# A change to a kernel

A Trainium2 kernel in Tile for eight cores. Each change is traced through the code before it is run; then its result is given, and at the end why.

## The inputs

From the reference program:

~~~python
kernel_name = 'mk_metaformer_d1_conv_nchw128_r4_de9199'
_drawn_inputs = setup_float32
def setup_float32(seed: int=0):
    np.random.seed(seed)
    _w = jnp.asarray
    def _rec_inputs():
        import jax
        import jax.numpy as jnp
        _gk = jax.random.key(0)
        x = -7.109e-05 + 0.9999 * jax.random.normal(jax.random.fold_in(_gk, 1), (8, 32, 64, 64), jnp.float32)
        return x
    x = _rec_inputs()
    def _L0_conv_setup():
        import jax, jax.numpy as jnp
        import numpy as np
        HEADS = 4
        DIM_HEAD = 32
        LN_EPS = 1e-05
        key = jax.random.key(0)
        k1, k2, k3 = jax.random.split(key, 3)
        B, C, T, F = (8, 32, 64, 64)
        hidden = HEADS * DIM_HEAD
        x = jax.random.normal(k1, (B, C, T, F), dtype=jnp.float32)
        w_qkv = jax.random.normal(k2, (hidden * 3, C), dtype=jnp.float32) * (1.0 / np.sqrt(C))
        b_qkv = jnp.zeros((hidden * 3,), dtype=jnp.float32)
        w_out = jax.random.normal(k3, (C, hidden), dtype=jnp.float32) * (1.0 / np.sqrt(hidden))
        b_out = jnp.zeros((C,), dtype=jnp.float32)
        g_ln = jnp.ones((C,), dtype=jnp.float32)
        return {'x': x, 'w_qkv': w_qkv, 'b_qkv': b_qkv, 'w_out': w_out, 'b_out': b_out, 'g_ln': g_ln}
    _L0_conv_all = _L0_conv_setup()
    _L0_conv_in = {k: v for k, v in _L0_conv_all.items() if k in ('w_qkv', 'b_qkv', 'w_out', 'b_out', 'g_ln')}
    del _L0_conv_all
    def _L0_ffn_setup():
        import jax, jax.numpy as jnp
        import numpy as np
        B, N, D, C, E, K = (8, 2048, 32, 32, 8, 2)
        key = jax.random.key(0)
        k0, k1, k2 = jax.random.split(key, 3)
        x = jax.random.normal(k0, (B, N, D), dtype=jnp.float32)
        router_w = jax.random.normal(k1, (D, E), dtype=jnp.float32) * 0.05
        router_b = jnp.zeros((E,), dtype=jnp.float32)
        expert_w = jax.random.normal(k2, (E, D, C), dtype=jnp.float32) * (1.0 / np.sqrt(D))
        expert_b = jnp.zeros((E, C), dtype=jnp.float32)
        return {'x': x, 'router_w': router_w, 'router_b': router_b, 'expert_w': expert_w, 'expert_b': expert_b}
    _L0_ffn_all = _L0_ffn_setup()
    _L0_ffn_in = {k: v for k, v in _L0_ffn_all.items() if k in ('router_w', 'router_b', 'expert_w', 'expert_b')}
    del _L0_ffn_all
    return {'x': x, 'L0_conv_w_qkv': _L0_conv_in['w_qkv'], 'L0_conv_b_qkv': _L0_conv_in['b_qkv'], 'L0_conv_w_out': _L0_conv_in['w_out'], 'L0_conv_b_out': _L0_conv_in['b_out'], 'L0_conv_g_ln': _L0_conv_in['g_ln'], 'L0_ffn_router_w': _L0_ffn_in['router_w'], 'L0_ffn_router_b': _L0_ffn_in['router_b'], 'L0_ffn_expert_w': _L0_ffn_in['expert_w'], 'L0_ffn_expert_b': _L0_ffn_in['expert_b']}
def setup_float32(seed=0):
    import zlib
    import numpy as np
    out = dict(_drawn_inputs(seed))
    spreads = {'L0_conv_b_qkv': (0.0, 2.0),
     'L0_conv_b_out': (0.0, 0.1),
     'L0_conv_g_ln': (1.0, 0.2),
     'L0_ffn_router_b': (0.0, 0.1),
     'L0_ffn_expert_b': (0.0, 0.1)}
    factors = {'L0_conv_w_qkv': 8.0, 'L0_conv_w_out': 8.0}
    for name, (base, spread) in spreads.items():
        noise = np.random.default_rng([zlib.crc32(name.encode()), seed]).standard_normal(out[name].shape)
        drawn = base * np.exp(spread * noise) if base else spread * noise
        out[name] = jnp.asarray(drawn.astype(out[name].dtype))
    for name, factor in factors.items():
        out[name] = (out[name] * factor).astype(out[name].dtype)
    return out
def setup_inputs():
    return {k: jnp.asarray(v).astype(jnp.bfloat16) for k, v in setup_float32(0).items()}
~~~

## The kernel

This version passes the check below.

~~~python
import numpy as np
import ml_dtypes
import concourse.bass as bass
from concourse import mybir
from concourse.libnrt import logical_to_physical_core_id, PhysicalAddress
from concourse.replica_groups import get_dma_mask_from_physical
F32 = mybir.dt.float32
F32R = mybir.dt.float32r
BF = mybir.dt.bfloat16
I32 = mybir.dt.int32
ACT = mybir.ActivationFunctionType
ALU = mybir.AluOpType
AX = mybir.AxisListType
ENG = mybir.EngineType
LN_EXP_SET = 6
NORM2_LIMIT = 160.0
def input_shard_spec():
    return {"x": (("core_a", "core_b", "hbm"), None, None, None)}
def kernel(tc, ins, outs):
    nc = tc.nc
    x_d = ins["x"]
    wqkv, bqkv = ins["L0_conv_w_qkv"], ins["L0_conv_b_qkv"]
    wout, bout, gln = ins["L0_conv_w_out"], ins["L0_conv_b_out"], ins["L0_conv_g_ln"]
    rw, rb = ins["L0_ffn_router_w"], ins["L0_ffn_router_b"]
    ew, eb = ins["L0_ffn_expert_w"], ins["L0_ffn_expert_b"]
    out = outs[0]
    p = np.arange(128)
    eye = np.eye(128)
    bdg = (p[:, None] // 32 == p[None, :] // 32).astype(np.float64)
    cen = eye - bdg / 32.0
    gm = (p[:, None] // 32 == np.arange(4)[None, :]).astype(np.float64)
    z = np.zeros((128, 44))
    for i in range(44):
        if i % 16 >= 12:
            z[:, i] = gm[:, i % 16 - 12]
    last = (p % 32 == 31).astype(np.float64)[:, None]
    sel = np.zeros((128, 4, 128))
    for t in range(4):
        for g in range(4):
            sel[32 * g + 4 * t + p // 32, t, p] = 1.0
    coef = np.ones((128, 2, 33))
    coef[:, 0, 32], coef[:, 1, 32] = 6.0 / 38.4, 0.0
    perm = ((p[:, None] % 32) * 4 + p[:, None] // 32 == p[None, :]).astype(np.float64)
    egm = (p[:, None] // 8 == np.arange(16)[None, :]).astype(np.float64)
    consts = np.concatenate([cen, bdg / 32.0, eye, gm, z, last, coef.reshape(128, 66), egm, perm], axis=1)
    NCB = consts.shape[1]
    cb_d = nc.inline_tensor(consts.astype(ml_dtypes.bfloat16), name="cst_b")
    se_d = nc.inline_tensor(sel.reshape(128, 512).astype(ml_dtypes.bfloat16), name="cst_e")
    with tc.sbuf_pool(name="per", bufs=1) as P, tc.sbuf_pool(name="wk", bufs=3) as W, \
            tc.psum_pool(name="pa", bufs=1) as PA0, tc.psum_pool(name="pb", bufs=3) as PB, \
            tc.psum_pool(name="pc", bufs=1) as PC:
        turn = []
        def PA(shape):
            turn.append(0)
            return PA0.tile(shape, F32, name="a%d" % (len(turn) % 2))
        nc.scalar.add_instruction(mybir.InstLoadActFuncSet(
            name=nc.get_next_instruction_name(), act_func_set_id=LN_EXP_SET, ins=[], outs=[]))
        wz = P.tile([128, 512], BF, name="wz")
        nc.vector.memset(wz[:], 0.0)
        xv = x_d[:, :, :, :].rearrange("b c (g t) f -> (b g) c (t f)", g=4)
        x = P.tile([128, 1024], BF, name="x")
        cb = P.tile([128, NCB], BF, name="cb")
        nc.sync.dma_start(out=x[:, 0:512], in_=xv[:, :, 0:512])
        nc.scalar.dma_start(out=cb[:], in_=cb_d[:, :])
        wb3 = P.tile([128, 3, 33], BF, name="wb3")
        nc.sync.dma_start(out=x[:, 512:1024], in_=xv[:, :, 512:1024])
        nc.scalar.dma_start(out=wb3[:, :, 0:32], in_=wqkv[:, :].rearrange("(s p) c -> p s c", s=3))
        nc.sync.dma_start(out=wb3[:, :, 32:33], in_=bqkv[:].rearrange("(s p) -> p s", s=3).unsqueeze(2))
        won = P.tile([32, 128], BF, name="won")
        nc.sync.dma_start(out=won[:], in_=wout[:, :])
        sel = P.tile([128, 4, 128], BF, name="sel")
        nc.sync.dma_start(out=sel[:].rearrange("p a b -> p (a b)"), in_=se_d[:, :])
        cenb, bdgb, ident = (cb[:, 128 * i:128 * i + 128] for i in range(3))
        gmb, zb, lastb = cb[:, 384:388], cb[:, 388:432], cb[:, 432:433]
        coef = cb[:, 433:499].rearrange("p (s c) -> p s c", s=2)
        egmb, permb = cb[:, 499:515], cb[:, 515:643]
        bog = P.tile([128, 2], BF, name="bog")
        nc.sync.dma_start(out=bog[:, 0:1], in_=bout[:].unsqueeze(0).unsqueeze(2).to_broadcast([4, 32, 1]))
        nc.sync.dma_start(out=bog[:, 1:2], in_=gln[:].unsqueeze(0).unsqueeze(2).to_broadcast([4, 32, 1]))
        rwr = P.tile([128, 8], BF, name="rwr")
        nc.sync.dma_start(out=rwr[:], in_=rw[:, :].unsqueeze(0).to_broadcast([4, 32, 8]))
        rbt = P.tile([128, 8], BF, name="rbt")
        nc.sync.dma_start(out=rbt[:], in_=rb[:].unsqueeze(0).to_broadcast([128, 8]))
        ebr = P.tile([128, 32], BF, name="ebr")
        nc.sync.dma_start(out=ebr[:], in_=eb[:, :].unsqueeze(0).to_broadcast([16, 8, 32]))
        ewr = P.tile([128, 8, 32], BF, name="ewr")
        for g in range(4):
            nc.gpsimd.dma_start(out=ewr[32 * g:32 * g + 32, :, :], in_=ew[:, :, :].rearrange("e d c -> d e c"))
        eps1 = P.tile([128, 1], F32, name="eps1")
        nc.vector.memset(eps1[:], 1e-6)
        eps2 = P.tile([128, 1], F32, name="eps2")
        nc.vector.memset(eps2[:], 1e-5)
        onec = P.tile([128, 1], BF, name="onec")
        nc.vector.memset(onec[:], 1.0)
        xt = P.tile([128, 32, 32], BF, name="xt")
        nc.gpsimd.memset(xt[:, :, 31:32], 1.0)
        order = tc.manual_schedule(engines={ENG.PE, ENG.Activation, ENG.DVE, ENG.Pool})
        order.__enter__()
        def warm(wd, n):
            for _ in range(n):
                nc.tensor.matmul(wd, wz[:, 0:128], wz[:, 0:wd.shape[-1]], start=True, stop=True)
        wd0 = PC.tile([128, 512], F32, name="pt")
        warm(wd0[:], 5)
        xl = P.tile([128, 1024], BF, name="xl")
        wT = P.tile([128, 2, 128], BF, name="wT")
        wr = P.tile([128, 2, 4, 32], BF, name="wr")
        halves = [slice(0, 512), slice(512, 1024)]
        parts = [slice(0, 256), slice(256, 512), slice(512, 1024)]
        sq = P.tile([128, 1024], BF, name="sq")
        xcs = [PB.tile([128, 512], F32, name="b") for _ in range(3)]
        vas = [PA([128, 512]) for _ in range(2)]
        lns = [P.tile([128, q.stop - q.start], F32, name="ln1%d" % q.start) for q in parts]
        rss = [P.tile([128, q.stop - q.start], F32, name="rs1%d" % q.start) for q in parts]
        def ln_1(i):
            nc.scalar.activation(lns[i][:], vas[i][:, 0:parts[i].stop - parts[i].start], ACT.Ln, bias=eps1[:, 0:1])
        def exp_1(i):
            nc.scalar.activation(rss[i][:], lns[i][:], ACT.Exp, scale=-0.5)
        def mul_1(i):
            nc.vector.tensor_tensor(xl[:, parts[i]], xcs[i][:, 0:parts[i].stop - parts[i].start], rss[i][:], ALU.mult)
        for i in range(2):
            nc.tensor.matmul(xcs[i][:, 0:256], cenb, x[:, parts[i]], start=True, stop=True)
            nc.scalar.activation(sq[:, parts[i]], xcs[i][:, 0:256], ACT.Square)
        nc.tensor.matmul(xcs[2][:], cenb, x[:, parts[2]], start=True, stop=True)
        for i in range(2):
            nc.tensor.matmul(vas[i][:, 0:256], bdgb, sq[:, parts[i]], start=True, stop=True)
        ln_1(0)
        ln_1(1)
        exp_1(0)
        exp_1(1)
        nc.vector.tensor_copy(wr[:], wb3[:, 0:2, 0:32].unsqueeze(2).to_broadcast([128, 2, 4, 32]))
        wsq = P.tile([128, 2, 33], BF, name="wsq")
        wsf = P.tile([128, 2, 33], F32, name="wsf")
        wn2 = P.tile([128, 2], F32, name="wn2")
        bad = P.tile([128, 2], BF, name="bad")
        flag = P.tile([1, 1], I32, name="flag")
        nc.gpsimd.tensor_tensor(wsq[:], wb3[:, 0:2, :], coef, ALU.mult)
        nc.gpsimd.tensor_tensor(wsf[:], wsq[:], wb3[:, 0:2, :], ALU.mult)
        tp = PC.tile([128, 288], F32, name="pt")
        for i in range(2):
            nc.tensor.matmul(tp[:, 128 * i:128 * i + 128], wr[:, i].rearrange("p g c -> p (g c)"), ident, start=True, stop=True)
        xcb = P.tile([128, 512], BF, name="xcb")
        nc.vector.tensor_copy(xcb[:], xcs[2][:])
        nc.vector.tensor_tensor(sq[:, parts[2]], xcb[:], xcb[:], ALU.mult)
        vas.append(PA([128, 512]))
        nc.tensor.matmul(tp[:, 256:288], won[:], cenb[0:32, 0:32], start=True, stop=True)
        nc.tensor.matmul(vas[2][:], bdgb, sq[:, parts[2]], start=True, stop=True)
        ln_1(2)
        exp_1(2)
        mul_1(0)
        nc.vector.tensor_copy(wT[:].rearrange("p a b -> p (a b)"), tp[:, 0:256])
        mul_1(1)
        wom = P.tile([128, 4, 32], BF, name="wom")
        nc.vector.scalar_tensor_tensor(wom[:], tp[:, 256:288].unsqueeze(1).to_broadcast([128, 4, 32]), 32.0 ** -0.5 / 4096.0,
                                       gmb.unsqueeze(2).to_broadcast([128, 4, 32]), ALU.mult, ALU.mult)
        nc.vector.reduce_sum(wn2[:], wsf[:], AX.X)
        bqf = P.tile([128, 1], F32, name="bqf")
        nc.vector.tensor_copy(bqf[:], wb3[:, 0, 32:33])
        nc.vector.tensor_scalar(bad[:], wn2[:], NORM2_LIMIT, None, ALU.is_ge)
        wqT, wkT = wT[:, 0, :], wT[:, 1, :]
        bocg = P.tile([128, 1], F32, name="bocg")
        boc = bocg[:, 0:1]
        glf = P.tile([128, 1], F32, name="glf")
        wvr = P.tile([128, 4, 32], BF, name="wvr")
        gx = P.tile([128, 4, 33], BF, name="gx")
        nc.gpsimd.tensor_copy(gx[:, :, 32:33], lastb.unsqueeze(1).to_broadcast([128, 4, 1]))
        nc.gpsimd.tensor_tensor(wvr[:, :, 0:31], wb3[:, 2, 0:31].unsqueeze(1).to_broadcast([128, 4, 31]),
                                wb3[:, 2, 31:32].unsqueeze(1).to_broadcast([128, 4, 31]), ALU.subtract)
        nc.gpsimd.tensor_copy(wvr[:, :, 31:32], wb3[:, 2, 32:33].unsqueeze(1).to_broadcast([128, 4, 1]))
        nc.gpsimd.tensor_copy(glf[:], bog[:, 1:2])
        rww = P.tile([128, 288], BF, name="rww")
        nc.gpsimd.tensor_tensor(rww[:, 0:32].rearrange("p (g e) -> p g e", g=4), rwr[:].unsqueeze(1).to_broadcast([128, 4, 8]),
                                gmb.unsqueeze(2).to_broadcast([128, 4, 8]), ALU.mult)
        nc.gpsimd.tensor_copy(rww[:, 32:288].rearrange("p (o e) -> p o e", e=8), ewr[:].rearrange("p e o -> p o e"))
        cgr = P.tile([128, 128], F32R, name="cgr")
        nc.gpsimd.tensor_scalar(cgr[:], cenb, glf[:, 0:1], None, ALU.mult)
        gmn = P.tile([128, 4], BF, name="gmn")
        nc.gpsimd.tensor_scalar(gmn[:], gmb, 1.0 / 32.0, None, ALU.mult)
        dgr = P.tile([128, 128], F32R, name="dgr")
        nc.gpsimd.tensor_scalar(dgr[:], permb, glf[:, 0:1], None, ALU.mult)
        ebd = P.tile([128, 4, 32, 4], BF, name="ebd")
        for t in range(4):
            nc.gpsimd.tensor_tensor(ebd[:, t], ebr[:].unsqueeze(2).to_broadcast([128, 32, 4]),
                                    egmb[:, 4 * t:4 * t + 4].unsqueeze(1).to_broadcast([128, 32, 4]), ALU.mult)
        cwx = P.tile([128, 288], BF, name="cwx")
        cwl = P.tile([128, 32], BF, name="cwl")
        cwt = P.tile([128, 288], F32R, name="cwt")
        qe = P.tile([128, 4, 1024], BF, name="qe")
        qn = P.tile([128, 4, 1024], BF, name="qn")
        pts = P.tile([128, 128], BF, name="pts")
        rk = P.tile([128, 1], F32, name="rk")
        mo = P.tile([128, 32], BF, name="mo")
        def grp(g):
            return slice(32 * g, 32 * g + 32)
        def q_mm(h, g2):
            qc = PA([128, 2, 512])
            for i in range(2):
                g = 2 * g2 + i
                nc.tensor.matmul(qc[:, i, :], wqT[grp(g), :], xl[grp(g), halves[h]], start=True, stop=True)
            return qc
        def q_act(h, g2, qc):
            nc.scalar.activation(qe[:, 2 * g2:2 * g2 + 2, halves[h]], qc[:], ACT.Exp, bias=bqf[:, 0:1])
        def q_exp(h, g2):
            q_act(h, g2, q_mm(h, g2))
        def q_sums(h):
            sp = PB.tile([128, 128], F32, name="b")
            for t in range(4):
                for g in range(4):
                    nc.tensor.matmul(sp[grp(g), :], zb[:, 12 - 4 * t:44 - 4 * t],
                                     qe[:, g, 512 * h + 128 * t:512 * h + 128 * t + 128], start=t == 0, stop=t == 3)
            return sp
        def q_ln(sp):
            lq = W.tile([128, 128], F32, name="lq")
            nc.scalar.activation(lq[:], sp[:], ACT.Ln)
            return lq
        def q_recip(lq):
            rq = W.tile([128, 128], BF, name="rq")
            nc.scalar.activation(rq[:], lq[:], ACT.Exp, scale=-1.0)
            return rq
        def q_spread(rq, *gs):
            rp = [PB.tile([128, 512], F32, name="b") for _ in gs]
            for t in range(4):
                for i, g in enumerate(gs):
                    nc.tensor.matmul(rp[i][:, 128 * t:128 * t + 128], sel[grp(g), t, :], rq[grp(g), :], start=True, stop=True)
            return rp
        def q_norm(h, g, rp):
            nc.vector.tensor_tensor(qn[:, g, halves[h]], rp[:], qe[:, g, halves[h]], ALU.mult)
        def k_mm(hh, g2):
            kp = PA([128, 2, 4, 128])
            for t in range(4):
                b = 128 * (4 * hh + t)
                for i in range(2):
                    g = 2 * g2 + i
                    nc.tensor.matmul(kp[:, i, t, :], xl[grp(g), b:b + 128], wkT[grp(g), :], start=True, stop=True)
            return kp
        def k_act(kp):
            ke = W.tile([128, 2, 4, 128], BF, name="ke")
            nc.scalar.activation(ke[:], kp[:], ACT.Exp)
            return ke
        def k_sums(pt, hh, g2, ke):
            for t in range(4):
                for i in range(2):
                    j = (2 * t + i) % 4
                    end = hh == 1 and g2 == 1 and t >= 2
                    nc.tensor.matmul(pt[grp(j), 0:128], xt[:, 16 * hh + 4 * t + 2 * g2 + i, :], ke[:, i, t, :], start=False, stop=end)
        def bound_pe():
            bdp = PB.tile([1, 1], F32, name="b")
            nc.tensor.matmul(bdp[:], onec[:], bad[:, 0:1], start=True, stop=False)
            nc.tensor.matmul(bdp[:], onec[:], bad[:, 1:2], start=False, stop=True)
            nc.vector.tensor_scalar(flag[:], bdp[:], 0.0, None, ALU.is_gt)
        def shifted_attention():
            wbd = P.tile([128, 2, 4, 128], BF, name="wbd")
            for i in range(2):
                nc.vector.tensor_tensor(wbd[:, i], wT[:, i].unsqueeze(1).to_broadcast([128, 4, 128]),
                                        gmb.unsqueeze(2).to_broadcast([128, 4, 128]), ALU.mult)
            wqb, wkb = (wbd[:, i].rearrange("p g m -> p (g m)") for i in range(2))
            ones = P.tile([128, 128], BF, name="ones")
            nc.vector.memset(ones[:], 1.0)
            mk8 = P.tile([128, 8], F32, name="mk8")
            for g in range(4):
                for h in range(2):
                    kc = PB.tile([128, 512], F32, name="b")
                    nc.tensor.matmul(kc[:], wbd[:, 1, g, :], xl[:, halves[h]], start=True, stop=True)
                    nc.vector.reduce_max(mk8[:, 2 * g + h:2 * g + h + 1], kc[:], AX.X)
            mk = P.tile([128, 1], BF, name="mk")
            nc.vector.reduce_max(mk[:], mk8[:], AX.X)
            mkp = PB.tile([1, 128], F32, name="b")
            nc.tensor.matmul(mkp[:], mk[:], ident, start=True, stop=True)
            nmk = P.tile([128, 128], BF, name="nmk")
            nc.vector.memset(nmk[:], 0.0)
            nc.vector.tensor_scalar(nmk[0:1, :], mkp[:], -1.0, None, ALU.mult)
            bqp = PB.tile([1, 128], BF, name="b")
            nc.tensor.transpose(bqp[:], wb3[:, 0, 32:33], ident)
            bqr = P.tile([128, 128], BF, name="bqr")
            nc.vector.memset(bqr[:], 0.0)
            nc.vector.tensor_copy(bqr[0:1, :], bqp[:])
            mq = P.tile([128, 8, 16], BF, name="mq")
            nmq = P.tile([128, 1024], BF, name="nmq")
            nc.vector.memset(nmq[:], 0.0)
            for t in range(8):
                qp = PB.tile([128, 512], F32, name="b")
                nc.tensor.matmul(qp[:], ones[:], bqr[:].unsqueeze(1).to_broadcast([128, 4, 128]), start=True, stop=False)
                nc.tensor.matmul(qp[:], xl[:, 128 * t:128 * t + 128], wqb, start=False, stop=True)
                nc.vector.reduce_max(mq[:, t, :], qp[:].rearrange("p (a d) -> p a d", d=32), AX.X)
            for h in range(2):
                mqp = PB.tile([16, 512], BF, name="b")
                for t in range(4):
                    nc.tensor.transpose(mqp[:, 128 * t:128 * t + 128], mq[:, 4 * h + t, :], ident)
                nc.vector.tensor_scalar(nmq[0:16, halves[h]], mqp[:], -1.0, None, ALU.mult)
            for h in range(2):
                for g in range(4):
                    qc = PB.tile([128, 512], F32, name="b")
                    nc.tensor.matmul(qc[:], sel[:, g, :], nmq[:, halves[h]], start=True, stop=False)
                    nc.tensor.matmul(qc[:], wbd[:, 0, g, :], xl[:, halves[h]], start=False, stop=True)
                    nc.scalar.activation(qe[:, g, halves[h]], qc[:], ACT.Exp, bias=bqf[:, 0:1])
            rf = P.tile([128, 512], F32, name="rf")
            rq = P.tile([128, 512], BF, name="rq5")
            for h in range(2):
                sp = PB.tile([128, 512], F32, name="b")
                for g in range(4):
                    nc.tensor.matmul(sp[grp(g), :], zb[:, 12:44], qe[:, g, halves[h]], start=True, stop=True)
                nc.vector.tensor_scalar(rf[:], sp[:], 0.5, None, ALU.max)
                nc.scalar.activation(rf[:], rf[:], ACT.Ln)
                nc.scalar.activation(rq[:], rf[:], ACT.Exp, scale=-1.0)
                for g in range(4):
                    rp = PB.tile([128, 512], F32, name="b")
                    nc.tensor.matmul(rp[:], sel[grp(g), 0, :], rq[grp(g), :], start=True, stop=True)
                    nc.vector.tensor_tensor(qn[:, g, halves[h]], rp[:], qe[:, g, halves[h]], ALU.mult)
            pp = PC.tile([128, 512], F32, name="pt")
            for t in range(8):
                kp = PB.tile([128, 512], F32, name="b")
                nc.tensor.matmul(kp[:], ones[:], nmk[:].unsqueeze(1).to_broadcast([128, 4, 128]), start=True, stop=False)
                nc.tensor.matmul(kp[:], xl[:, 128 * t:128 * t + 128], wkb, start=False, stop=True)
                ke = W.tile([128, 512], BF, name="kes")
                nc.scalar.activation(ke[:], kp[:], ACT.Exp)
                nc.tensor.matmul(pp[:], xt[:, 4 * t:4 * t + 4, :].rearrange("p g c -> p (g c)"), ke[:], start=t == 0, stop=t == 7)
            for j in range(4):
                nc.vector.tensor_copy(pts[grp(j), :], pp[grp(j), 128 * j:128 * j + 128])
        def m_chain(n=0):
            mp = PB.tile([128, 512], F32, name="b")
            warm(mp[:, 256:512], n)
            for h in range(4):
                nc.tensor.matmul(mp[grp(h), 0:33], pts[:, grp(h)], gx[:, h, :], start=True, stop=True)
            nc.vector.reciprocal(rk[:], mp[:, 32:33])
            nc.vector.tensor_scalar(mo[:], mp[:, 0:32], rk[:, 0:1], None, ALU.mult)
        def attention():
            pt = PC.tile([128, 512], F32, name="pt")
            def idle(n):
                for _ in range(n):
                    nc.tensor.matmul(pt[:, 256:512], wz[:, 0:128], wz[:, 0:256], start=False, stop=False)
            nc.tensor.matmul(pt[:], wz[:, 0:128], wz[:], start=True, stop=False)
            kp = k_mm(0, 0)
            ke00 = k_act(kp)
            idle(1)
            ra, rb = q_spread(rq0, 0, 1)
            q_norm(0, 0, ra)
            q_norm(0, 1, rb)
            idle(3)
            sp = q_sums(1)
            lq1 = q_ln(sp)
            kp = k_mm(0, 1)
            ke01 = k_act(kp)
            (rc,) = q_spread(rq0, 2)
            q_norm(0, 2, rc)
            idle(1)
            kp = k_mm(1, 0)
            rq1 = q_recip(lq1)
            ke10 = k_act(kp)
            (rd,) = q_spread(rq0, 3)
            q_norm(0, 3, rd)
            k_sums(pt, 0, 0, ke00)
            kp = k_mm(1, 1)
            ke11 = k_act(kp)
            ra, rb = q_spread(rq1, 0, 1)
            q_norm(1, 0, ra)
            q_norm(1, 1, rb)
            k_sums(pt, 0, 1, ke01)
            (rc,) = q_spread(rq1, 2)
            idle(1)
            q_norm(1, 2, rc)
            k_sums(pt, 1, 0, ke10)
            idle(2)
            (rd,) = q_spread(rq1, 3)
            k_sums(pt, 1, 1, ke11)
            nc.vector.tensor_copy(pts[:], pt[:, 0:128])
            q_norm(1, 3, rd)
            m_chain(4)
        wd = PA([128, 512])
        warm(wd[:, 0:256], 9)
        q_exp(0, 0)
        wd = PB.tile([128, 256], F32, name="b")
        warm(wd[:], 2)
        mul_1(2)
        gxp = PB.tile([128, 128], F32, name="b")
        nc.tensor.matmul(gxp[:], wvr[:].rearrange("p j c -> p (j c)"), wom[:].rearrange("p h c -> p (h c)"), start=True, stop=True)
        q_exp(0, 1)
        bound_pe()
        xtp = PC.tile([128, 32, 32], BF, name="pt")
        for t in range(8):
            nc.tensor.transpose(xtp[:, 4 * t:4 * t + 4, :].rearrange("p g c -> p (g c)"), xl[:, 128 * t:128 * t + 128], ident)
        nc.vector.tensor_copy(gx[:, :, 0:32], gxp[:].rearrange("p (h c) -> p h c", h=4))
        q_exp(1, 0)
        need = nc.values_load(flag[0:1, 0:1], engines=(ENG.PE, ENG.Activation, ENG.DVE), min_val=0, max_val=1)
        nc.vector.tensor_copy(xt[:, :, 0:31], xtp[:, :, 0:31])
        cwp = PB.tile([128, 512], F32, name="b")
        warm(cwp[:, 0:256], 2)
        nc.tensor.matmul(cwp[:, 0:288], cenb, rww[:], start=True, stop=True)
        nc.tensor.matmul(cwp[:, 288:289], cenb, bog[:, 0:1], start=True, stop=True)
        nc.vector.tensor_copy(cwx[:], cwp[:, 0:288])
        nc.vector.tensor_tensor(cwl[:], cwp[:, 0:32], cwx[:, 0:32], ALU.subtract)
        nc.vector.tensor_scalar(cwt[:], cwp[:, 0:288], glf[:, 0:1], None, ALU.mult)
        nc.vector.tensor_copy(bocg[:, 0:1], cwp[:, 288:289])
        qc = q_mm(1, 1)
        sp = q_sums(0)
        lq0 = q_ln(sp)
        rq0 = q_recip(lq0)
        q_act(1, 1, qc)
        with tc.If(need, preferred_fallthrough_block=False) as cmp:
            shifted_attention()
            m_chain()
        with cmp.Else():
            attention()
        tmp = P.tile([128, 1024], F32R, name="tmp")
        gT = P.tile([128, 2, 128], BF, name="gT")
        ys = P.tile([128, 8, 1024], BF, name="ys")
        zt = P.tile([128, 8, 1024], BF, name="zt")
        G = [128, 4, 4, 8]
        class Half:
            def __init__(self, h):
                self.h, self.s = h, halves[h]
            def proj(self):
                self.op = PB.tile([128, 512], F32, name="b")
                for g in range(4):
                    nc.tensor.matmul(self.op[grp(g), :], mo[:], qn[:, g, self.s], start=True, stop=True)
            def square2(self):
                self.sq2 = W.tile([128, 512], BF, name="sq2")
                nc.scalar.activation(self.sq2[:], self.op[:], ACT.Square, bias=boc)
            def var2(self):
                self.va = PA([128, 512])
                nc.tensor.matmul(self.va[:], bdgb, self.sq2[:], start=True, stop=True)
            def ln2(self):
                self.ln = W.tile([128, 512], F32, name="ln512")
                nc.scalar.activation(self.ln[:], self.va[:], ACT.Ln, bias=eps2[:, 0:1])
            def exp2(self):
                self.rs = W.tile([128, 512], F32, name="rs512")
                nc.scalar.activation(self.rs[:], self.ln[:], ACT.Exp, scale=-0.5)
            def norm2(self):
                nc.vector.scalar_tensor_tensor(tmp[:, self.s], self.op[:], boc, self.rs[:], ALU.add, ALU.mult)
            def center(self):
                self.tc = PB.tile([128, 512], F32, name="b")
                nc.tensor.matmul(self.tc[:], cenb, x[:, self.s], start=True, stop=False)
            def center_tmp(self):
                nc.tensor.matmul(self.tc[:], cgr[:], tmp[:, self.s], start=False, stop=True)
            def square3(self):
                self.sq3 = W.tile([128, 512], BF, name="sq3")
                nc.scalar.activation(self.sq3[:], self.tc[:], ACT.Square)
            def logits_x(self):
                self.lv = PB.tile([128, 4, 36], F32, name="b") if self.h else wd[:, 0:144].rearrange("p (t c) -> p t c", t=4)
                for t in range(4):
                    c = slice(512 * self.h + 128 * t, 512 * self.h + 128 * t + 128)
                    nc.tensor.matmul(self.lv[:, t, 0:32], x[:, c], cwx[:, 0:32], start=t == 0, stop=False)
                    nc.tensor.matmul(self.lv[:, t, 0:32], x[:, c], cwl[:], start=False, stop=False)
            def logits(self):
                for t in range(4):
                    c = slice(512 * self.h + 128 * t, 512 * self.h + 128 * t + 128)
                    nc.tensor.matmul(self.lv[:, t, 0:32], tmp[:, c], cwt[:, 0:32], start=False, stop=t == 3)
            def var3(self):
                for t in range(4):
                    nc.tensor.matmul(self.lv[:, t, 32:36], self.sq3[:, 128 * t:128 * t + 128], gmn[:], start=True, stop=True)
            def dev3(self):
                l3 = W.tile([128, 4, 4], F32, name="l3")
                nc.scalar.activation(l3[:], self.lv[:, :, 32:36], ACT.Ln, bias=eps2[:, 0:1])
                self.r3 = W.tile([128, 4, 4], F32, name="r3")
                nc.scalar.activation(self.r3[:], l3[:], ACT.Exp, scale=-0.5)
            def experts_x(self, u, g2):
                y = PA([128, 2, 2, 256])
                for k in range(2):
                    for i in range(2):
                        b = 512 * self.h + 128 * (2 * u + k)
                        g = grp(2 * g2 + i)
                        nc.tensor.matmul(y[:, i, k, :], x[g, b:b + 128], cwx[g, 32:288], start=k == 0, stop=False)
                return y
            def experts(self, u, g2, y=None):
                y = y or self.experts_x(u, g2)
                for k in range(2):
                    for i in range(2):
                        b = 512 * self.h + 128 * (2 * u + k)
                        g = grp(2 * g2 + i)
                        nc.tensor.matmul(y[:, i, k, :], tmp[g, b:b + 128], cwt[g, 32:288], start=False, stop=k == 1)
                return y
            def copy(self, u, g2, y, dve=False):
                k = 4 * self.h + 2 * u
                d = ys[:, k:k + 2].rearrange("p t (g c) -> p g t c", g=4)[:, 2 * g2:2 * g2 + 2]
                if dve:
                    nc.vector.tensor_copy(d, y[:])
                else:
                    nc.scalar.copy(d, y[:])
            def scores(self):
                lr = W.tile(G, F32, name="lr")
                nc.vector.tensor_tensor(lr[:], self.lv[:, :, 0:32].rearrange("p t (g e) -> p t g e", e=8),
                                        self.r3[:].unsqueeze(3).to_broadcast(G), ALU.mult)
                self.lg = W.tile(G, F32, name="lg")
                nc.vector.tensor_tensor(self.lg[:], lr[:], rbt[:].unsqueeze(1).unsqueeze(2).to_broadcast(G), ALU.add)
            def tops(self, ts=range(4)):
                if 0 in ts:
                    self.mx = W.tile([128, 4, 4, 8], F32, name="mx")
                for t in ts:
                    for g in range(4):
                        nc.vector.max(self.mx[:, t, g, :], self.lg[:, t, g, :])
            def shifted(self):
                m1, m2 = self.mx[:, :, :, 0:1], self.mx[:, :, :, 1:2]
                self.dd = W.tile([128, 4, 4, 9], F32, name="dd")
                nc.vector.tensor_tensor(self.dd[:, :, :, 8:9], m2, m1, ALU.subtract)
                nc.vector.tensor_tensor(self.dd[:, :, :, 0:8], self.lg[:], m1.to_broadcast(G), ALU.subtract)
                self.d2 = W.tile(G, F32, name="d2")
                (nc.vector if self.h else nc.gpsimd).tensor_tensor(self.d2[:], self.lg[:], m2.to_broadcast(G), ALU.subtract)
            def exps(self):
                self.ex = W.tile([128, 4, 4, 9], F32, name="ex")
                nc.scalar.activation(self.ex[:], self.dd[:], ACT.Exp)
            def gates(self):
                dn = W.tile([128, 4, 4], F32, name="dn")
                nc.vector.tensor_scalar(dn[:], self.ex[:, :, :, 8], 1.0, None, ALU.add)
                em = W.tile(G, F32, name="em")
                nc.vector.scalar_tensor_tensor(em[:], self.d2[:], 0.0, self.ex[:, :, :, 0:8], ALU.is_ge, ALU.mult)
                nc.vector.reciprocal(dn[:], dn[:])
                dr = W.tile([128, 4, 4], F32, name="dr")
                nc.vector.tensor_tensor(dr[:], dn[:], self.r3[:], ALU.mult)
                self.gr = W.tile(G, BF, name="gr")
                nc.vector.tensor_tensor(self.gr[:], em[:], dr[:].unsqueeze(3).to_broadcast(G), ALU.mult)
                self.gt = W.tile(G, BF, name="gt")
                nc.gpsimd.tensor_tensor(self.gt[:], em[:], dn[:].unsqueeze(3).to_broadcast(G), ALU.mult)
            def times(self, t, eng):
                k = 4 * self.h + t
                eng.tensor_tensor(zt[:, k, :].rearrange("p (o g e) -> p g o e", g=4, e=8),
                                  ys[:, k, :].rearrange("p (g o e) -> p g o e", g=4, e=8),
                                  self.gr[:, t].unsqueeze(2).to_broadcast([128, 4, 32, 8]), ALU.mult)
            def turn_pe(self):
                self.gtp = PC.tile([128, 128], BF, name="pt")
                nc.tensor.transpose(self.gtp[:], self.gt[:].rearrange("p t g e -> p (t g e)"), ident)
            def turn_copy(self):
                nc.scalar.copy(gT[:, self.h], self.gtp[:])
        class Chunk:
            def __init__(self, s):
                self.s, self.w = s, s.stop - s.start
            def residual(self):
                self.bank = PB.tile([128, 512], F32, name="b")
                self.fp = self.bank[:, 0:self.w]
                nc.tensor.matmul(self.fp, permb, x[:, self.s], start=True, stop=False)
                nc.tensor.matmul(self.fp, dgr[:], tmp[:, self.s], start=False, stop=False)
            def idle(self, n):
                for _ in range(n):
                    nc.tensor.matmul(self.bank[:, 256:512], wz[:, 0:128], wz[:, 0:256], start=False, stop=False)
            def bias(self, last=False):
                for i in range(self.w // 128):
                    k = self.s.start // 128 + i
                    nc.tensor.matmul(self.fp[:, 128 * i:128 * i + 128], ebd[:, k % 4].rearrange("p c g -> p (c g)"), gT[:, k // 4],
                                     start=False, stop=last and i == self.w // 128 - 1)
            def add(self, i, last=False):
                k = self.s.start // 128 + i
                for e in range(8):
                    nc.tensor.matmul(self.fp[:, 128 * i:128 * i + 128], zt[:, k, :].rearrange("p (m e) -> p m e", e=8)[:, :, e],
                                     ident, start=False, stop=last and e == 7)
            def finish(self):
                f = own[:, self.s]
                nc.scalar.copy(f, self.fp)
                return f
        chunks = [slice(256 * i, 256 * i + 256) for i in range(4)]
        own = P.tile([128, 1024], BF, name="own")
        recv = [P.tile([128, 8, c.stop - c.start], BF, name="recv%d" % c.start) for c in chunks]
        A, B = Half(0), Half(1)
        C = [Chunk(c) for c in chunks]
        wd = PC.tile([128, 512], F32, name="pt")
        def idle(n, open=False):
            if not open:
                warm(wd[:, 256:512], n)
                return
            for _ in range(n):
                nc.tensor.matmul(wd[:, 256:512], wz[:, 0:128], wz[:, 0:256], start=False, stop=False)
        wd = PC.tile([128, 512], F32, name="pt")
        def idle(n, open=False):
            if not open:
                warm(wd[:, 256:512], n)
                return
            for _ in range(n):
                nc.tensor.matmul(wd[:, 256:512], wz[:, 0:128], wz[:, 0:256], start=False, stop=False)
        A.proj()
        A.square2()
        B.proj()
        B.square2()
        A.center()
        idle(2)
        A.var2()
        A.ln2()
        A.exp2()
        A.logits_x()
        idle(2, True)
        B.var2()
        B.ln2()
        B.exp2()
        idle(2, True)
        y00 = A.experts_x(0, 0)
        idle(2, True)
        y01 = A.experts_x(0, 1)
        A.norm2()
        A.center_tmp()
        A.experts(0, 0, y00)
        A.logits()
        A.square3()
        B.norm2()
        A.copy(0, 0, y00, True)
        B.center()
        A.var3()
        B.center_tmp()
        A.experts(0, 1, y01)
        A.dev3()
        B.square3()
        C[0].residual()
        B.logits_x()
        C[0].idle(2)
        B.logits()
        A.copy(0, 1, y01)
        B.var3()
        A.scores()
        B.dev3()
        y10 = A.experts(1, 0)
        C[0].idle(1)
        A.copy(1, 0, y10)
        A.tops()
        y11 = A.experts(1, 1)
        C[1].residual()
        C[0].idle(2)
        A.shifted()
        A.exps()
        A.copy(1, 1, y11)
        B.scores()
        B.tops(range(2))
        A.gates()
        A.times(1, nc.gpsimd)
        A.times(0, nc.vector)
        A.times(3, nc.gpsimd)
        y00 = B.experts(0, 0)
        C[2].residual()
        B.copy(0, 0, y00)
        B.tops(range(2, 4))
        B.shifted()
        y01 = B.experts(0, 1)
        C[0].idle(2)
        B.copy(0, 1, y01)
        A.turn_pe()
        y10 = B.experts(1, 0)
        C[0].add(0)
        B.exps()
        A.turn_copy()
        A.times(2, nc.vector)
        B.copy(1, 0, y10)
        B.gates()
        C[0].bias()
        C[0].add(1, True)
        y11 = B.experts(1, 1)
        C[1].bias()
        C[1].add(0)
        fin = [C[0].finish()]
        B.times(0, nc.vector)
        B.copy(1, 1, y11)
        C[3].residual()
        B.times(1, nc.vector)
        B.turn_pe()
        B.turn_copy()
        C[1].add(1, True)
        B.times(2, nc.vector)
        C[2].add(0)
        fin.append(C[1].finish())
        C[2].bias()
        C[2].add(1, True)
        B.times(3, nc.vector)
        C[3].bias()
        fin.append(C[2].finish())
        C[3].add(0)
        C[3].add(1, True)
        fin.append(C[3].finish())
        order.__exit__(None, None, None)
        pid = nc.sync.partition_id()
        with tc.collective(replica_groups=[list(range(8))], shared_outs=[r[:] for r in recv], sems=len(chunks)) as cc:
            for arm in tc.SwitchCoreId([ENG.Pool], n=128):
                rank = arm.logical % 8
                base = arm.logical - rank
                me = arm.pa.phys
                if rank:
                    to = logical_to_physical_core_id(base)
                    pa = PhysicalAddress.from_phys(to)
                    for i in range(len(chunks)):
                        cc.remote_dma(recv[i][:, rank, :], fin[i], remote_sem=cc.sems[i], pid=pa.pnc,
                                      routing_id=pa.rid, dma_engine_mask=get_dma_mask_from_physical(me, to))
                else:
                    n = sum(bin(get_dma_mask_from_physical(logical_to_physical_core_id(base + r), me)).count("1")
                            for r in range(1, 8))
                    cc.wait_entry_barrier(synchronizes=[r[:] for r in recv])
                    for i in range(len(chunks)):
                        cc.wait_inc(cc.sems[i], n, acquire=[recv[i][:]])
        ov = out[:, :, :, :].rearrange("b c t f -> b (c t f)").rearrange("b (p j) -> p b j", p=128)
        with tc.If(pid == 0):
            for i, s in enumerate(chunks):
                if i == len(chunks) - 1:
                    nc.sync.dma_start(out=ov[:, 0, 512:1024], in_=own[:, 512:1024])
                nc.sync.dma_start(out=ov[:, 1:8, s], in_=recv[i][:, 1:8, :])
                if i == 1:
                    nc.sync.dma_start(out=ov[:, 0, 0:512], in_=own[:, 0:512])
~~~

## The check

Each version is built for the chip and then run in the instruction-level simulator with its race detector on. The run must end, and the outputs must be finite and agree with the reference within bounds. A version can fail by a data race, a semaphore race, a deadlock, NaN or inf, wrong values, a read of memory that it has not written, or a refusal by the build. The simulator fills memory that was never written with NaN and refuses most reads of bytes that still belong to an earlier tile. Tile gives a tile its slot at its first write; tiles of one tag take their slots in the order in which the code first writes them, while other ready work may be reordered; a deadlock over slots is found when the kernel is built.

## Change 1, to the kernel above

~~~diff
--- before.py
+++ after.py
@@ -61,7 +61,8 @@
         x = P.tile([128, 1024], BF, name="x")
         cb = P.tile([128, NCB], BF, name="cb")
         nc.sync.dma_start(out=x[:, 0:512], in_=xv[:, :, 0:512])
-        nc.scalar.dma_start(out=cb[:], in_=cb_d[:, :])
+        nc.scalar.dma_start(out=cb[:, 0:256], in_=cb_d[:, 0:256])
+        nc.scalar.dma_start(out=cb[:, 256:NCB], in_=cb_d[:, 256:NCB])
         wb3 = P.tile([128, 3, 33], BF, name="wb3")
         nc.sync.dma_start(out=x[:, 512:1024], in_=xv[:, :, 512:1024])
         nc.scalar.dma_start(out=wb3[:, :, 0:32], in_=wqkv[:, :].rearrange("(s p) c -> p s c", s=3))
@@ -337,13 +338,13 @@
             idle(3)
             sp = q_sums(1)
             lq1 = q_ln(sp)
+            rq1 = q_recip(lq1)
             kp = k_mm(0, 1)
             ke01 = k_act(kp)
             (rc,) = q_spread(rq0, 2)
             q_norm(0, 2, rc)
             idle(1)
             kp = k_mm(1, 0)
-            rq1 = q_recip(lq1)
             ke10 = k_act(kp)
             (rd,) = q_spread(rq0, 3)
             q_norm(0, 3, rd)
@@ -358,11 +359,11 @@
             idle(1)
             q_norm(1, 2, rc)
             k_sums(pt, 1, 0, ke10)
+            (rd,) = q_spread(rq1, 3)
             idle(2)
-            (rd,) = q_spread(rq1, 3)
+            q_norm(1, 3, rd)
             k_sums(pt, 1, 1, ke11)
             nc.vector.tensor_copy(pts[:], pt[:, 0:128])
-            q_norm(1, 3, rd)
             m_chain(4)
         wd = PA([128, 512])
         warm(wd[:, 0:256], 9)
@@ -400,6 +401,7 @@
         with cmp.Else():
             attention()
         tmp = P.tile([128, 1024], F32R, name="tmp")
+        xs = P.tile([128, 1024], BF, name="xs")
         gT = P.tile([128, 2, 128], BF, name="gT")
         ys = P.tile([128, 8, 1024], BF, name="ys")
         zt = P.tile([128, 8, 1024], BF, name="zt")
@@ -430,6 +432,8 @@
                 nc.tensor.matmul(self.tc[:], cenb, x[:, self.s], start=True, stop=False)
             def center_tmp(self):
                 nc.tensor.matmul(self.tc[:], cgr[:], tmp[:, self.s], start=False, stop=True)
+            def sum(self):
+                nc.gpsimd.scalar_tensor_tensor(xs[:, self.s], tmp[:, self.s], glf[:, 0:1], x[:, self.s], ALU.mult, ALU.add)
             def square3(self):
                 self.sq3 = W.tile([128, 512], BF, name="sq3")
                 nc.scalar.activation(self.sq3[:], self.tc[:], ACT.Square)
@@ -460,11 +464,15 @@
                         nc.tensor.matmul(y[:, i, k, :], x[g, b:b + 128], cwx[g, 32:288], start=k == 0, stop=False)
                 return y
             def experts(self, u, g2, y=None):
-                y = y or self.experts_x(u, g2)
+                full = y is None
+                y = PA([128, 2, 2, 256]) if full else y
                 for k in range(2):
                     for i in range(2):
                         b = 512 * self.h + 128 * (2 * u + k)
                         g = grp(2 * g2 + i)
+                        if full:
+                            nc.tensor.matmul(y[:, i, k, :], xs[g, b:b + 128], cwx[g, 32:288], start=k == 0, stop=k == 1)
+                            continue
                         nc.tensor.matmul(y[:, i, k, :], tmp[g, b:b + 128], cwt[g, 32:288], start=False, stop=k == 1)
                 return y
             def copy(self, u, g2, y, dve=False):
@@ -578,19 +586,20 @@
         B.exp2()
         idle(2, True)
         y00 = A.experts_x(0, 0)
-        idle(2, True)
-        y01 = A.experts_x(0, 1)
+        idle(1, True)
         A.norm2()
+        A.sum()
         A.center_tmp()
         A.experts(0, 0, y00)
         A.logits()
         A.square3()
         B.norm2()
+        B.sum()
         A.copy(0, 0, y00, True)
+        A.var3()
         B.center()
-        A.var3()
         B.center_tmp()
-        A.experts(0, 1, y01)
+        y01 = A.experts(0, 1)
         A.dev3()
         B.square3()
         C[0].residual()
@@ -641,11 +650,11 @@
         fin = [C[0].finish()]
         B.times(0, nc.vector)
         B.copy(1, 1, y11)
+        B.times(1, nc.vector)
+        C[1].add(1, True)
         C[3].residual()
-        B.times(1, nc.vector)
         B.turn_pe()
         B.turn_copy()
-        C[1].add(1, True)
         B.times(2, nc.vector)
         C[2].add(0)
         fin.append(C[1].finish())
~~~

### Trace

1. The diff, hunk by hunk.
 - `cb` load: one scalar-queue DMA becomes two, columns 0:256 and 256:NCB (NCB = 643).
 - `attention()`: `rq1 = q_recip(lq1)` moves up to just after `lq1`. Tags `lq`, `rq`; ACT order.
 - End of `attention()`: `q_spread(rq1, 3)` moves ahead of `idle(2)`, and `q_norm(1, 3, rd)` ahead of `k_sums(pt, 1, 1, ke11)` and the `pts` copy. PB tag `b`.
 - New SBUF tile `xs` [128, 1024] BF; new method `sum` on Pool.
 - `experts`: without a given `y` it runs one bf16 matmul from `xs` per (k, i), instead of an x part and a tmp part. Tags `a0`/`a1`.
 - Main sequence: `y01` is no longer prefilled; `A.sum()` and `B.sum()` are added; `A.var3` goes before `B.center`; one idle call shrinks.
 - Tail: `C[1].add(1, True)` and `B.times(1)` go before `C[3].residual()`.

2. `cb` split. The ranges 0:256 and 256:643 tile all 643 columns. `cenb` and `bdgb` lie in 0:256; `ident` starts at column 256, `gmb` at 384 and `permb` ends at 643, so no named view straddles the cut. Both DMAs carry their own tracked dependencies, so a reader of `ident` waits for the second one. Queue order between the two is not relied on. Closed.

3. `rq1` earlier. ACT order becomes ke00, lq1, rq1, ke01, ke10. Does ACT now wait on something behind it? `q_recip(lq1)` needs only `lq1`, written by the ACT instruction before it, and Tile orders that read. `lq1` needs `sp` from `q_sums(1)`, which reads `qe` for h=1; its last writer is `q_act(1, 1, qc)`, issued before the If. `rq` has 3 slots for rq0 and rq1. No cycle.

4. `rd` moved. PB first writes in `attention()` stay ra, rb, sp, rc, rd, ra, rb, rc, rd, mp: only PE work on `pt` lies between the old and new places. The last `rd` takes the slot of rq1's `ra`, released by `q_norm(1, 0, ra)`, which is ahead on DVE. `q_norm(1, 3, rd)` now precedes the `pts` copy on DVE; it needs only the spread matmuls, which precede `k_sums(pt, 1, 1, ke11)` on PE. So DVE does not wait on PE work that waits on DVE. Then `mp` needs one of the `b` slots, freed by the norms before it.

5. Does a spread's `start=True` disturb the open group in `pt`? `rd` is in a PB bank, `pt` in the PC bank. The Trainium skill's PSUM page puts the clearing over one bank and the written quadrants, so `pt` keeps its bits. The idle matmuls add zero products into `pt[:, 256:512]` with `start=False`.

6. `sum`: `nc.gpsimd.scalar_tensor_tensor(xs[:, self.s], tmp[:, self.s], glf[:, 0:1], x[:, self.s], ALU.mult, ALU.add)`. All operands are in SBUF, all start at partition 0, all have 512 columns; the scalar is [128, 1] F32. No PSUM operand, so Pool's PSUM ban is not touched. `tmp` is F32R, 4 bytes; Pool already writes F32R in `cgr` and `dgr`. Whether this operation is accepted on Pool is the open question: the printed kernel uses it on `nc.vector` only, and the Trainium skill does not say that Pool lacks it. It stays a residual risk.

7. Writers before `sum`. `tmp[:, 0:512]` comes from `A.norm2()` immediately before `A.sum()`; `tmp[:, 512:1024]` from `B.norm2()` before `B.sum()`. `glf` is written on Pool by `tensor_copy(glf[:], bog[:, 1:2])`, and each Q7 core reads the same 16 partitions it wrote. The method name `sum` lives in the class, so the later builtin call `n = sum(bin(...) ...)` is not shadowed.

8. Readers of `xs`. `A.experts(0,1)`, `(1,0)`, `(1,1)` read columns 0:512; the first is after `A.sum()`. B's four calls come after `B.sum()` and read 512:1024. For u=1, k=1, h=1: b = 512 + 128·3 = 896, ending at 1024. Every byte is written first.

9. PSUM in the full branch. `y` is 2·2·256·4 = 4 KiB, two banks, i selecting the bank. Trip (k=0, i=0): `start=True` clears bank 0 and writes columns 0:256. (0,1): bank 1. (1,0): `start=False` on columns 256:512 of bank 0, whose bits are clear, so it overwrites. (1,1) alike, with `stop`. The two row groups in a trip go to different banks. No stale sum.
 `A.experts(0, 0, y00)` passes a tile, so `full` is False; the x prefill for k=0 and 1 still precedes the tmp products.

10. Tag parity. PA calls after the If: A.var2, B.var2, y00, y01, y10, y11, then B's four. Is `y01` displaced? Between its old and new call sites stand center, logits, squares and var3, none calling PA. The order and parity are unchanged. `y01` takes the slot of `B.va`, freed by `B.ln2()`; y10 takes that of y00, freed by the DVE copy, already issued.

11. `A.var3` moved. It reads `sq3`, from `A.square3()` on ACT, which needs `A.center_tmp`, earlier on PE. Its `start=True` clears bits in the PC bank holding `lv`, but `A.logits()` finished accumulating before it, and no open idle on `wd` follows. `B.center` needs a `b` slot: A.op's, freed by `A.norm2`, ahead on DVE. Neither waits in a ring.

12. Tail. `C[1].add(1, True)` reads `zt[:, 3]` from `A.times(3, nc.gpsimd)`, long issued. `C[3].residual()` takes C[0]'s bank, freed by `C[0].finish()`. `B.times(1)` reads `ys[:, 5]`, from B's u=0 copies. Nothing waits forward.

13. Values. `cwt` is `glf` times `cwp`, so tmp·cwt equals (g·tmp)·cwp; x + g·tmp against bf16 `cwx` is the same sum. New error: bf16 rounding of `xs` and weights, about 2^-9 relative, comparable with the bf16 rounding of `ys`. Expert choice still uses `cwl` and the F32R logits, so the top-2 selection does not move.

14. Space: `xs` adds 2 KiB per partition. The large tiles (`ys`, `zt`, `recv` at 16 KiB each, `qe`, `qn` at 8) leave wide room below 208 KiB.

15. Weighing. No race, ring of waits or stale read emerged. The riskiest new access is the `xs` read in `experts`, closed by `A.sum()` and `B.sum()` preceding every full call. What remains is a possible build refusal of the Pool instruction of step 6, and a small chance that the extra rounding counts. The forecast is a pass.

Verdict before the run: it passes the check (chance of passing: 77 in 100).

### Result

The version was refused by the build.

~~~text
ValueError: I-780: Engine Pool is invalid for TensorScalarPtr instruction. Must be DVE. A scalar_tensor_tensor runs only on the Vector engine (DVE), and the compiler refuses the program. Use nc.vector.scalar_tensor_tensor
~~~

## Trying a fix

Step 6 left this open as its residual risk. The I-780 message settles it: `nc.gpsimd.scalar_tensor_tensor` in `sum` becomes TensorScalarPtr on Pool, which must be DVE. `nc.vector` keeps one rounding into `xs`; no other printed line puts this operation on Pool.

~~~diff
--- before.py
+++ after.py
@@ -434,5 +434,5 @@
                 nc.tensor.matmul(self.tc[:], cgr[:], tmp[:, self.s], start=False, stop=True)
             def sum(self):
-                nc.gpsimd.scalar_tensor_tensor(xs[:, self.s], tmp[:, self.s], glf[:, 0:1], x[:, self.s], ALU.mult, ALU.add)
+                nc.vector.scalar_tensor_tensor(xs[:, self.s], tmp[:, self.s], glf[:, 0:1], x[:, self.s], ALU.mult, ALU.add)
             def square3(self):
                 self.sq3 = W.tile([128, 512], BF, name="sq3")
~~~

DVE accepts the operation, as `norm2` shows. Each `sum` now follows its `norm2` on DVE and waits for no PE or ACT result beyond that, so the fixed DVE order gains no ring. No tile, slot or byte is added. The refusal may have hidden a second fault: the bf16 rounding of `xs`, or an F32R input on DVE, which the kernel does not otherwise use. Both seem small risks. Chance of passing: 86 in 100.

The patched version passed the check.

The run confirms that moving `sum` to `nc.vector` cures the refusal and that `xs` stays within the bounds; it says nothing of a chip, where the patched version was not run. The patch gives up the change's Pool placement, so both sums take a place in the Vector order. A Pool `tensor_scalar` by `glf`, as for `cgr`, and then a `tensor_tensor` is another place to mend, untested.

## Why change 1 failed

The rule comes from the builder's message: a `scalar_tensor_tensor` runs only on the Vector engine. Operand memory, shape, dtype and ordering play no part. `A.sum()` and `B.sum()` each emit the refused form, and either is enough. Before the change the rule was kept because all three printed calls, in `wom`, `norm2` and `gates`, are on `nc.vector`.

On a chip. The build refuses this version, so no program exists and nothing reaches a chip.

The trace in hindsight. Step 6 reached the right line and asked the right question, "Whether this operation is accepted on Pool is the open question". It noted that the kernel uses the operation "on `nc.vector` only", and then left the matter as a "residual risk". The absence of a stated ban was treated as permission.

The printed code leaned the other way. The compute calls on `nc.gpsimd` in the passing kernel are only `memset`, `tensor_copy`, `tensor_tensor` and `tensor_scalar`. In `gates` the fused `em` is on Vector although Pool takes the plain `tensor_tensor` for `gt`. That is a strong hint, not proof; the rule itself is the builder's.

Step 13's worry about the bf16 `xs` is settled for the check: the patched version still feeds `xs` to every expert call except `A.experts(0, 0, y00)`, and it passed. The slot and parity counts of steps 10 to 12 hold on recount. Step 15 ranked the refusal only as "possible", where an operation new to its engine deserved more weight.

To carry over. When a change puts an operation on an engine where no printed line runs it, check that the engine accepts that exact operation, not just its operands. A fused `scalar_tensor_tensor` belongs on `nc.vector`; work meant for Pool has to be written in operations that Pool accepts, such as the `tensor_scalar` and `tensor_tensor` that the kernel already runs there.
